# A change to a kernel

A Trainium2 kernel in Tile for eight cores. Each change is traced through the code before it is run; then its result is given, and at the end why.

## The inputs

From the reference program:

~~~python
kernel_name = 'mk_adaln_d1_jaxref_r8_ba7110'
~~~

The reference program's inputs, by name, type and shape, before any split over the cores:

~~~text
L0_attn_x: bfloat16 [1, 2048, 128]
L0_attn_w_qkv: bfloat16 [128, 16, 192]
L0_attn_w_out: bfloat16 [16, 64, 128]
L0_ffn_Wr: bfloat16 [8, 128]
L0_ffn_br: bfloat16 [8]
L0_ffn_W1: bfloat16 [8, 512, 128]
L0_ffn_b1: bfloat16 [8, 512]
L0_ffn_W2: bfloat16 [8, 128, 512]
L0_ffn_b2: bfloat16 [8, 128]
L0_c: bfloat16 [1, 128]
L0_wmod: bfloat16 [128, 768]
~~~

## The kernel

This version passes the check below.

~~~python
import concourse.bass as bass
import concourse.tile as tile
from concourse import mybir
F32 = mybir.dt.float32
BF = mybir.dt.bfloat16
ALU = mybir.AluOpType
ACT = mybir.ActivationFunctionType
AX = mybir.AxisListType
ET = mybir.EngineType
GROUPS = [list(range(8))]
SHARD8 = ("core_a", "core_b", "hbm")
T = 2048
EPS = 1e-5
QCHUNKS = [(0, 384), (384, 384), (768, 256), (1024, 256), (1280, 256), (1536, 256), (1792, 256)]
PIECES = [(0, 1024), (1024, 768), (1792, 256)]
WC = 1032
def input_shard_spec():
    return {
        "L0_ffn_W1": (SHARD8, None, None),
        "L0_ffn_W2": (SHARD8, None, None),
    }
def kernel(tc, ins, outs):
    nc = tc.nc
    x = ins["L0_attn_x"]
    wqkv = ins["L0_attn_w_qkv"]
    wout = ins["L0_attn_w_out"]
    Wr, br = ins["L0_ffn_Wr"], ins["L0_ffn_br"]
    W1, b1, W2, b2 = ins["L0_ffn_W1"], ins["L0_ffn_b1"], ins["L0_ffn_W2"], ins["L0_ffn_b2"]
    c_in, wmod = ins["L0_c"], ins["L0_wmod"]
    out = outs[0]
    NP = len(PIECES)
    with (
        tc.sbuf_pool(name="const", bufs=1) as cp,
        tc.sbuf_pool(name="work", bufs=2) as wp,
        tc.sbuf_pool(name="probs", bufs=4) as pp,
        tc.psum_pool(name="psS", bufs=2) as psS,
        tc.psum_pool(name="psO", bufs=1) as psO,
        tc.psum_pool(name="psM", bufs=3) as psM,
        tc.manual_schedule(engines={ET.PE, ET.DVE, ET.Activation, ET.Pool, ET.SP}),
    ):
        nc.scalar.preload_act_table_set("natural_log_exp_and_others")
        hall1 = cp.tile([128, 8, 64], BF, name="hall1")
        hall2 = cp.tile([128, 8, 128], BF, name="hall2")
        wall = cp.tile([128, 8, WC], BF, name="wall")
        orecv = [cp.tile([128, 8, n // 8], BF, name=f"orecv{i}") for i, (_, n) in enumerate(PIECES)]
        frecv = cp.tile([128, 8, 1], F32, name="frecv")
        yrecv = [cp.tile([n // 8, 8, 128], BF, name=f"yrecv{i}") for i, (_, n) in enumerate(PIECES)]
        xs0 = cp.tile([128, 4, 128], BF, name="xs0")
        xo1 = cp.tile([64, 128], BF, name="xo1")
        xo2 = cp.tile([128, 128], BF, name="xo2")
        cT = cp.tile([128, 1], BF, name="cT")
        wm = cp.tile([128, 768], BF, name="wm")
        wqn = cp.tile([128, 2, 3, 64], BF, name="wqn")
        nc.scalar.dma_start(out=xs0[:], in_=x[0, 0:512, :].rearrange("(p t) e -> p t e", t=4))
        nc.scalar.dma_start(out=cT[:], in_=c_in.rearrange("o p -> p o"))
        nc.scalar.dma_start(out=wm[:], in_=wmod[:, :])
        pid_sp = nc.sync.partition_id()
        nc.sync.dma_start(out=xo1[:], in_=x[0, bass.ds(pid_sp * 64 + 512, 64), :])
        nc.sync.dma_start(out=wqn[:].rearrange("e h s d -> e h (s d)"), in_=wqkv[:, bass.ds(pid_sp * 2, 2), :])
        nc.sync.dma_start(out=xo2[:], in_=x[0, bass.ds(pid_sp * 128 + 1024, 128), :])
        w1n = cp.tile([128, 4, 128], BF, name="w1n")
        nc.sync.dma_start(out=w1n[:], in_=W1[0].rearrange("(c p) d -> p c d", p=128))
        w2n = cp.tile([128, 512], BF, name="w2n")
        nc.sync.dma_start(out=w2n[:], in_=W2[0])
        b1o = cp.tile([128, 4], BF, name="b1o")
        b2o = cp.tile([128, 1], BF, name="b2o")
        with nc.allow_non_contiguous_dma(reason="one small bias vector, loaded once"):
            nc.sync.dma_start(out=b1o[:], in_=b1[bass.ds(pid_sp, 1), :].rearrange("o (c p) -> p (o c)", p=128))
            nc.sync.dma_start(out=b2o[:], in_=b2[bass.ds(pid_sp, 1), :].rearrange("o p -> p o"))
        b1z = cp.tile([128, 128], BF, name="b1z")
        nc.sync.dma_start(out=b1z[0:32, :], in_=b1.rearrange("e (c p) -> (e c) p", p=128))
        wrn = cp.tile([8, 128], BF, name="wrn")
        nc.sync.dma_start(out=wrn[:], in_=Wr[:, :])
        brn = cp.tile([1, 8], BF, name="brn")
        nc.sync.dma_start(out=brn[:], in_=br[:].unsqueeze(0))
        b2n = cp.tile([8, 128], BF, name="b2n")
        nc.sync.dma_start(out=b2n[:], in_=b2[:, :])
        xown = []
        for i, (t0, n) in enumerate(PIECES):
            t = cp.tile([n // 8, 128], BF, name=f"xown{i}")
            nc.sync.dma_start(out=t[:], in_=x[0, bass.ds(pid_sp * (n // 8) + t0, n // 8), :])
            xown.append(t)
        wo = cp.tile([128, 8, 128], BF, name="wo")
        nc.sync.dma_start(out=wo[:], in_=wout.rearrange("(r h) d e -> (h d) r e", h=2))
        zer = cp.tile([128, 512], BF, name="zer")
        nc.vector.memset(zer[:], 0.0)
        epsc = cp.tile([128, 1], F32, name="epsc")
        nc.vector.memset(epsc[:], EPS)
        mhalf = cp.tile([128, 1], F32, name="mhalf")
        nc.vector.memset(mhalf[:], -0.5)
        onesf = cp.tile([128, 128], F32, name="onesf")
        nc.vector.memset(onesf[:], 1.0)
        v = cp.tile([128, 16, 2, 65], BF, name="v")
        nc.vector.memset(v[:, :, :, 64:65], 1.0)
        identf = cp.tile([128, 128], F32, name="identf")
        nc.gpsimd.affine_select(out=identf[:], in_=onesf[:], compare_op=ALU.is_equal, fill=0.0,
                                base=0, pattern=[[1, 128]], channel_multiplier=-1)
        ident = cp.tile([128, 128], BF, name="ident")
        nc.gpsimd.tensor_copy(ident[:], identf[:])
        wq = cp.tile([128, 3, 2, 64], BF, name="wq")
        mod = cp.tile([128, 6], F32, name="mod")
        sc1 = cp.tile([128, 2], F32, name="sc1")
        gate = cp.tile([128, 2], F32, name="gate")
        sg = cp.tile([128, 1], F32, name="sg")
        sil = cp.tile([128, 1], F32, name="sil")
        sil2 = cp.tile([128, 2], BF, name="sil2")
        def warm(k, cols=512):
            w = psM.tile([128, 512], F32, name="warm", tag="m")
            for j in range(k):
                nc.tensor.matmul(w[:, 0:cols], lhsT=zer[:, 0:128], rhs=zer[:, 0:cols], start=True, stop=True)
        def gates():
            gmag = cp.tile([128, 2], F32, name="gmag")
            gsgn = cp.tile([128, 2], F32, name="gsgn")
            nc.vector.scalar_tensor_tensor(out=gmag[:], in0=mod[:, 2::3], scalar=-1.0, in1=mod[:, 2::3],
                                           op0=ALU.mult, op1=ALU.max)
            nc.vector.tensor_scalar(gsgn[:], mod[:, 2::3], 0.0, 2.0, op0=ALU.is_ge, op1=ALU.mult)
            nc.vector.tensor_scalar_max(gmag[:], gmag[:], 0.25)
            nc.vector.scalar_tensor_tensor(out=gate[:], in0=gsgn[:], scalar=-1.0, in1=gmag[:],
                                           op0=ALU.add, op1=ALU.mult)
        qT = cp.tile([128, T], BF, name="qT")
        kT = cp.tile([128, T], BF, name="kT")
        h0 = cp.tile([128, 512], BF, name="h0")
        hown1 = cp.tile([128, 64], BF, name="hown1")
        hown2 = cp.tile([128, 128], BF, name="hown2")
        def hsrc(c):
            if c == 0:
                return [h0[:]], [h0[:, t * 128:(t + 1) * 128] for t in range(4)]
            if c == 1:
                return [hall1[:]], [hall1[:, 2 * t:2 * t + 2, :].rearrange("e r p -> e (r p)") for t in range(4)]
            r0 = 4 * (c - 2)
            return [hall2[:, r0:r0 + 4, :]], [hall2[:, r0 + t, :] for t in range(4)]
        def evac(eng, o, i):
            if eng == "a":
                nc.scalar.copy(o, i)
            else:
                nc.vector.tensor_copy(o, i)
        def kq_mm(c, w):
            ps = psM.tile([128, 512], F32, name="psqk", tag="m")
            hs = hsrc(c)[0]
            for k, h in enumerate(hs):
                n = 512 // len(hs)
                nc.tensor.matmul(ps[:, k * n:(k + 1) * n], lhsT=wq[:, w, :, :].rearrange("e h d -> e (h d)"), rhs=h,
                                 start=True, stop=True)
            return ps
        def v_mm(c):
            psv = psM.tile([128, 4, 2, 64], F32, name="psv", tag="m")
            for t in range(4):
                nc.tensor.matmul(psv[:, t, :, :].rearrange("p h d -> p (h d)"), lhsT=hsrc(c)[1][t],
                                 rhs=wq[:, 2, :, :].rearrange("e h d -> e (h d)"), start=True, stop=True)
            return psv
        def kqv(c, engs="vvv"):
            cs = slice(c * 512, (c + 1) * 512)
            ps = kq_mm(c, 1)
            yield
            evac(engs[0], kT[:, cs], ps[:])
            ps = kq_mm(c, 0)
            yield
            evac(engs[1], qT[:, cs], ps[:])
            ps = v_mm(c)
            yield
            evac(engs[2], v[:, c * 4:(c + 1) * 4, :, 0:64], ps[:])
        wown = cp.tile([128, WC], BF, name="wown")
        w2g = cp.tile([128, 512], BF, name="w2g")
        nb1T = cp.tile([128, 32], F32, name="nb1T")
        wrT = cp.tile([128, 8], F32, name="wrT")
        wog = cp.tile([128, 8, 128], BF, name="wog")
        brB = cp.tile([128, 8], F32, name="brB")
        gB = cp.tile([128, 2, 128], F32, name="gB")
        b2z = cp.tile([128, 128], BF, name="b2z")
        cz = cp.tile([128, 128], BF, name="cz")
        cy = cp.tile([128, 128], BF, name="cy")
        desc8 = cp.tile([128, 8], F32, name="desc8")
        ohT = cp.tile([128, 128], BF, name="ohT")
        def late_constants():
            nc.gpsimd.memset(b1z[32:64, :], 0.0)
            nc.gpsimd.memset(b1z[64:128, :], 0.0)
            nc.gpsimd.memset(b2z[:], 0.0)
            nc.gpsimd.memset(cz[:], 0.0)
            nc.gpsimd.memset(cy[:], 0.0)
            nc.gpsimd.memset(ohT[:], 0.0)
            nc.gpsimd.memset(wown[:, 1024:WC], 0.0)
            for e in range(8):
                nc.gpsimd.memset(desc8[:, e:e + 1], float(8 - e))
        def weights(cc):
            nc.vector.tensor_scalar_mul(w2g[:], w2n[:], gate[:, 1:2])
            psw = psM.tile([128, 4, 128], BF, name="psw1", tag="m")
            for k in range(4):
                nc.tensor.transpose(psw[:, k, :], w1n[:, k, :], ident[:])
            yield
            nc.vector.tensor_copy(wown[:, 0:512], psw[:].rearrange("p a b -> p (a b)"))
            psw = psM.tile([128, 4, 128], BF, name="psw2", tag="m")
            for k in range(4):
                nc.tensor.transpose(psw[:, k, :], w2g[:, k * 128:(k + 1) * 128], ident[:])
            yield
            nc.vector.tensor_copy(wown[:, 512:1024], psw[:].rearrange("p a b -> p (a b)"))
            yield
            psc = psM.tile([128, 1], F32, name="psc", tag="m")
            for k in range(4):
                nc.tensor.matmul(psc[:], lhsT=wown[:, 512 + k * 128:512 + (k + 1) * 128], rhs=b1o[:, k:k + 1],
                                 start=(k == 0), stop=(k == 3))
            yield
            nc.vector.scalar_tensor_tensor(out=wown[:, 1024:1025], in0=b2o[:], scalar=gate[:, 1:2], in1=psc[:],
                                           op0=ALU.mult, op1=ALU.add)
            yield
            inc = cc.remote_dma_broadcast_einops(wall[:], wown[:], remote_sem=cc.sems[0], repeat="R p f -> S p R f")
            cc.wait_inc(cc.sems[0], inc, acquire=[wall[:]])
        def tables():
            dgs = []
            for g in range(2):
                dg = wp.tile([128, 128], F32, name="dg", tag="dg")
                nc.gpsimd.tensor_scalar_mul(dg[:], identf[:], gate[:, g:g + 1])
                dgs.append(dg)
            yield
            yield
            psg = psM.tile([128, 2, 128], F32, name="psg", tag="m")
            for g in range(2):
                nc.tensor.matmul(psg[:, g, :], lhsT=onesf[:], rhs=dgs[g][:], start=True, stop=True)
            yield
            nc.vector.tensor_copy(gB[:], psg[:])
            psb = psM.tile([128, 64], BF, name="psb", tag="m")
            nc.tensor.transpose(psb[:, 0:32], b1z[0:32, :], ident[0:32, 0:32])
            nc.tensor.transpose(psb[:, 32:40], wrn[:], ident[0:8, 0:8])
            yield
            nc.gpsimd.tensor_tensor(out=b2z[0:8, :], in0=b2n[:], in1=gB[0:8, 1, :], op=ALU.mult)
            nc.gpsimd.tensor_tensor(out=wog[:], in0=wo[:], in1=gB[:, 0, :].unsqueeze(1).to_broadcast([128, 8, 128]),
                                    op=ALU.mult)
            nc.vector.tensor_scalar_mul(nb1T[:], psb[:, 0:32], -1.0)
            nc.vector.tensor_copy(wrT[:], psb[:, 32:40])
            brf = cp.tile([1, 8], F32, name="brf")
            nc.vector.tensor_copy(brf[:], brn[:])
            yield
            psr = psM.tile([128, 8], F32, name="psbr", tag="m")
            nc.tensor.matmul(psr[:], lhsT=onesf[0:1, :], rhs=brf[:], start=True, stop=True)
            yield
            nc.vector.tensor_copy(brB[:], psr[:])
        def constants_T():
            pst = psM.tile([8, 128], BF, name="pscz", tag="m")
            nc.tensor.transpose(pst[:], wall[:, :, 1024], ident[:])
            nc.gpsimd.tensor_copy(cy[0:8, :], b2z[0:8, :])
            yield
            nc.vector.tensor_copy(cz[0:8, :], pst[:])
            nc.gpsimd.tensor_copy(cy[0:4, :], cz[0:4, :])
        rinv = cp.tile([128, 16, 2], F32, name="rinv")
        oT = cp.tile([128, T], BF, name="oT")
        def chunk_units(q0, n):
            kd, nt = q0 // 128, n // 128
            segs = [(kd + i, i, nt - i) for i in range(nt)] + [(j, 0, nt) for j in range(kd)]
            units, u, used = [], [], 0
            for (j, t0, w) in segs:
                while w:
                    k = min(w, 4 - used)
                    u.append((j, used * 128, t0, k))
                    used, t0, w = used + k, t0 + k, w - k
                    if used == 4:
                        units.append((u, 512))
                        u, used = [], 0
            if u:
                units.append((u, used * 128))
            return units
        steps = []
        for ci, (q0, n) in enumerate(QCHUNKS):
            us = chunk_units(q0, n)
            for ui, (u, used) in enumerate(us):
                steps.append((ci, u, used, ui == 0, ui == len(us) - 1))
        S, P, ACC = {}, {}, {}
        def qk(i):
            ci, u, used, _, _ = steps[i]
            s = psS.tile([128, 2, 512], F32, name="s", tag="S")
            for (j, so, t0, w) in u:
                for h in range(2):
                    hs = slice(h * 64, h * 64 + 64)
                    q0 = QCHUNKS[ci][0] + t0 * 128
                    nc.tensor.matmul(s[:, h, so:so + w * 128], lhsT=kT[hs, j * 128:(j + 1) * 128],
                                     rhs=qT[hs, q0:q0 + w * 128], start=True, stop=True)
            S[i] = s
        def ex(i):
            ci, u, used, _, _ = steps[i]
            p = pp.tile([128, 2, 512], BF, name="p", tag="p")
            nc.scalar.activation(p[:, :, 0:used], S[i][:, :, 0:used], ACT.Exp, scale=0.125)
            for (j, so, t0, w) in u:
                if j == QCHUNKS[ci][0] // 128 + t0:
                    nc.gpsimd.affine_select(out=p[:, :, so:so + 128], in_=p[:, :, so:so + 128],
                                            compare_op=ALU.is_ge, fill=0.0, base=0,
                                            pattern=[[0, 2], [1, 128]], channel_multiplier=-1)
            P[i] = p
        def pv(i):
            ci, u, used, fst, lst = steps[i]
            nt = QCHUNKS[ci][1] // 128
            if fst:
                ACC[ci] = psO.tile([128, 3, 2, 65], F32, name="acc", tag="acc")
            acc = ACC[ci]
            mms = [(j, so + (t - t0) * 128, t, h) for (j, so, t0, w) in u for t in range(t0, t0 + w) for h in range(2)]
            for k, (j, o, t, h) in enumerate(mms):
                nc.tensor.matmul(acc[:, t, h, :], lhsT=P[i][:, h, o:o + 128], rhs=v[:, j, h, :],
                                 start=fst and k == 0, stop=lst and k == len(mms) - 1, skip_group_check=True)
        def normalise(ci):
            q0, n = QCHUNKS[ci]
            nt, k0 = n // 128, q0 // 128
            on = wp.tile([128, 3, 2, 64], BF, name="on", tag="on")
            nc.vector.reciprocal(rinv[:, k0:k0 + nt, :], ACC[ci][:, 0:nt, :, 64])
            nc.vector.tensor_tensor(out=on[:, 0:nt], in0=ACC[ci][:, 0:nt, :, 0:64],
                                    in1=rinv[:, k0:k0 + nt, :].unsqueeze(3).to_broadcast([128, nt, 2, 64]), op=ALU.mult)
            return on
        def out_T(ci, on):
            q0, n = QCHUNKS[ci]
            nt = n // 128
            pst = psM.tile([128, 3, 128], BF, name="psto", tag="m")
            for t in range(nt):
                nc.tensor.transpose(pst[:, t, :], on[:, t, :, :].rearrange("p h d -> p (h d)"), ident[:])
            yield
            nc.vector.tensor_copy(oT[:, q0:q0 + n], pst[:, 0:nt, :].rearrange("p t q -> p (t q)"))
        def a2a(cc, i):
            t0, n = PIECES[i]
            inc = cc.remote_dma_broadcast_einops(
                orecv[i][:], oT[:, t0:t0 + n].rearrange("p (s f) -> p s f", s=8),
                remote_sem=cc.sems[1 + 2 * i], rearrange="R p S f -> S p R f")
            cc.wait_inc(cc.sems[1 + 2 * i], inc, acquire=[orecv[i][:]])
        def result(cc, i, y):
            m = PIECES[i][1] // 8
            inc = cc.remote_dma_broadcast_einops(yrecv[i][:], y[0:m, :], remote_sem=cc.sems[2 + 2 * i],
                                                 repeat="R p e -> S p R e")
            cc.wait_inc(cc.sems[2 + 2 * i], inc, acquire=[yrecv[i][:]])
        def store(i):
            t0, n = PIECES[i]
            return nc.sync.dma_start(out=out[0, t0:t0 + n, :].rearrange("(r p) e -> p r e", r=8), in_=yrecv[i][:])
        def outproj(i, psx):
            m = PIECES[i][1] // 8
            nc.tensor.matmul(psx[0:m, :], lhsT=ident[0:m, 0:m], rhs=xown[i][:], start=True, stop=False)
            for r in range(8):
                nc.tensor.matmul(psx[0:m, :], lhsT=orecv[i][:, r, :], rhs=wog[:, r, :], start=False, stop=(r == 7))
        def ln2_stats(i, psx, tail):
            m = PIECES[i][1] // 8
            st = wp.tile([128, 6], F32, name="st2", tag="st2")
            mv = wp.tile([128, 2], F32, name="mv2", tag="mv2")
            rs = wp.tile([128, 1], F32, name="rs2", tag="rs2")
            nc.vector.bn_stats(st[0:m, :], psx[0:m, :])
            nc.vector.bn_aggr(mv[0:m, :], st[0:m, :])
            if tail:
                nc.scalar.activation(rs[0:m, :], mv[0:m, 1:2], ACT.Ln, bias=epsc[0:m, :])
                nc.scalar.activation(rs[0:m, :], rs[0:m, :], ACT.Exp, scale=-0.5)
            else:
                vr = wp.tile([128, 1], F32, name="vr2", tag="vr2")
                nc.gpsimd.tensor_scalar_add(vr[0:m, :], mv[0:m, 1:2], EPS)
                nc.gpsimd.tensor_tensor(out=rs[0:m, :], in0=vr[0:m, :], in1=mhalf[0:m, 0:1], op=ALU.pow)
            return mv, rs
        def ln2_norm(i, m, src, mv, rs):
            xn = wp.tile([128, 128], F32, name="xn2", tag="xn2")
            nc.vector.tensor_scalar(xn[0:m, :], src, mv[0:m, 0:1], rs[0:m, 0:1], op0=ALU.subtract, op1=ALU.mult)
            return xn
        def route(m, psl, st, dts):
            lg = wp.tile([128, 8], F32, name="lg", tag="lg")
            nc.vector.tensor_add(lg[0:m, :], psl[0:m, :], brB[0:m, :])
            mx = wp.tile([128, 2], F32, name="mx", tag="mx")
            nc.vector.reduce_max(mx[0:m, 0:1], lg[0:m, :], axis=AX.X)
            yield
            sc = wp.tile([128, 8], F32, name="sc", tag="sc")
            nc.vector.scalar_tensor_tensor(out=sc[0:m, :], in0=lg[0:m, :], scalar=mx[0:m, 0:1], in1=desc8[0:m, :],
                                           op0=ALU.is_ge, op1=ALU.mult)
            nc.vector.reduce_max(mx[0:m, 1:2], sc[0:m, :], axis=AX.X)
            yield
            for dt in dts:
                oh = wp.tile([128, 8], dt, name="oh", tag=f"oh{dt}")
                nc.vector.tensor_scalar(oh[0:m, :], sc[0:m, :], mx[0:m, 1:2], None, op0=ALU.is_equal)
                st["oh", dt] = oh
        def front(cc, i, st, dts, dense=False):
            m = PIECES[i][1] // 8
            a2a(cc, i)
            yield
            yield
            if dense:
                yield
            psx = psM.tile([128, 128], F32, name="psx", tag="m")
            outproj(i, psx)
            if not dense:
                yield
            x2 = cp.tile([m, 128], F32, name=f"x2_{i}")
            mv, rs = ln2_stats(i, psx, False)
            nc.vector.tensor_copy(x2[:], psx[0:m, :])
            if not dense:
                yield
                yield
            xn = ln2_norm(i, m, x2[:], mv, rs)
            yield
            pst = psM.tile([128, 128], F32, name="pst2", tag="m")
            nc.tensor.transpose(pst[:, 0:m], xn[0:m, :], identf[0:m, 0:m])
            if not dense:
                yield
            h2f = wp.tile([128, 128], F32, name="h2f", tag="h2f")
            nc.vector.tensor_scalar(h2f[:, 0:m], pst[:, 0:m], sc1[:, 1:2], mod[:, 3:4], op0=ALU.mult, op1=ALU.add)
            h2 = cp.tile([128, m], BF, name=f"h2_{i}")
            nc.gpsimd.tensor_copy(h2[:], h2f[:, 0:m])
            yield
            psl = psM.tile([128, 8], F32, name="psl", tag="m")
            nc.tensor.matmul(psl[0:m, :], lhsT=h2f[:, 0:m], rhs=wrT[:], start=True, stop=True)
            st.update(x2=x2, h2=h2, m=m, route=route(m, psl, st, dts))
        def piece(cc, i, st):
            m, h2, prev = st["m"], st["h2"], st["x2"]
            def zmm(e):
                zt = psM.tile([128, 4, m], F32, name="psz", tag="m")
                for k in range(4):
                    nc.tensor.matmul(zt[:, k, :], lhsT=wall[:, e, k * 128:(k + 1) * 128], rhs=h2[:], start=True, stop=True)
                return zt
            z = zmm(0)
            yield
            hz, y = {}, {}
            for e in range(10):
                if e < 3:
                    next(st["route"], None)
                if e < 8:
                    hz[e] = wp.tile([128, 4, m], BF, name="hz", tag="hz")
                    nc.vector.tensor_tensor(out=hz[e][:], in0=z[:], in1=nb1T[:, e * 4:(e + 1) * 4].unsqueeze(2)
                                            .to_broadcast([128, 4, m]), op=ALU.max)
                if e >= 2:
                    f = e - 2
                    ya = wp.tile([128, 128], F32, name="ya", tag="ya")
                    nc.vector.scalar_tensor_tensor(out=ya[0:m, :], in0=y[f][0:m, :], scalar=st["oh", F32][0:m, f:f + 1],
                                                   in1=prev[0:m, :], op0=ALU.mult, op1=ALU.add)
                    prev = ya
                if e < 7:
                    z = zmm(e + 1)
                if 1 <= e <= 8:
                    f = e - 1
                    y[f] = psM.tile([128, 128], F32, name="psy", tag="m")
                    for k in range(4):
                        nc.tensor.matmul(y[f][0:m, :], lhsT=hz[f][:, k, :], rhs=wall[:, f, 512 + k * 128:512 + (k + 1) * 128],
                                         start=(k == 0), stop=(k == 3))
                if e == 8:
                    pso = psM.tile([8, m], F32, name="psoT", tag="m")
                    nc.tensor.matmul(pso[:], lhsT=st["oh", BF][0:m, :], rhs=ident[0:m, 0:m], start=True, stop=True)
                yield
            nc.vector.tensor_copy(ohT[0:8, :], pso[:])
            yield
            psk = psM.tile([128, 128], F32, name="pscon", tag="m")
            nc.tensor.matmul(psk[0:m, :], lhsT=ohT[:], rhs=cz[:], start=True, stop=True)
            yield
            yo = wp.tile([128, 128], BF, name="yo", tag="yo")
            nc.vector.tensor_add(yo[0:m, :], psk[0:m, :], prev[0:m, :])
            keep["A"] = yo
        def frontB(cc, ci, on, st):
            run(out_T(ci, on))
            yield from front(cc, 1, st, (BF,), dense=True)
            yield
            run(st["route"])
        class Moe:
            def __init__(self, m, ytile, table):
                self.m, self.y = m, ytile
                self.z, self.hz = {}, {}
                self.table = table
            def bias(self, e, n, pool, tag, dve=False):
                shape = [128, n * 4, self.m] if tag != "S" else [128, 1024 // self.m, self.m]
                self.z[e] = pool.tile(shape, F32, name="zl", tag=tag)
                if not dve:
                    nc.tensor.matmul(self.z[e][:, 0:n * 4, :], lhsT=b1z[:], rhs=ident[:, e * 4:(e + n) * 4].unsqueeze(2)
                                     .to_broadcast([128, n * 4, self.m]), start=True, stop=False, skip_group_check=True)
            def zz(self, e, n, h2, dve=False):
                for j in range(n * 4):
                    f = e * 4 + j
                    nc.tensor.matmul(self.z[e][:, j, :], lhsT=wall[:, f // 4, (f % 4) * 128:(f % 4 + 1) * 128],
                                     rhs=h2[:], start=dve, stop=dve or j == n * 4 - 1, skip_group_check=True)
            def act(self, e, n, dve=False):
                self.hz[e] = cp.tile([128, n * 4, self.m], BF, name=f"hz{self.m}_{e}")
                src = self.z[e][:, 0:n * 4, :]
                if dve:
                    nc.vector.tensor_tensor(out=self.hz[e][:], in0=src, in1=nb1T[:, e * 4:(e + n) * 4].unsqueeze(2)
                                            .to_broadcast([128, n * 4, self.m]), op=ALU.max)
                else:
                    nc.scalar.activation(self.hz[e][:], src, ACT.Relu)
            def bias_y(self):
                nb, ne = self.y.shape[1], self.y.shape[2]
                for b in range(nb):
                    nc.tensor.matmul(self.y[:, b], lhsT=self.table[:], rhs=ident[:, b * ne:(b + 1) * ne].unsqueeze(2)
                                     .to_broadcast([128, ne, self.m]), start=True, stop=False, skip_group_check=True)
            def yy(self, e, n):
                ne = self.y.shape[2]
                for f in range(e, e + n):
                    for k in range(4):
                        nc.tensor.matmul(self.y[:, f // ne, f % ne, :], lhsT=wall[:, f, 512 + k * 128:512 + (k + 1) * 128],
                                         rhs=self.hz[e][:, (f - e) * 4 + k, :], start=False, stop=(k == 3),
                                         skip_group_check=True)
        def spread(psb, m, oh):
            nb, ne = psb.shape[1], psb.shape[2]
            for e in range(8):
                nc.tensor.matmul(psb[:, e // ne, e % ne, :], lhsT=oh[0:m, e:e + 1].to_broadcast([m, 128]), rhs=ident[0:m, 0:m],
                                 start=True, stop=True)
        def range_check(safe):
            g1 = cp.tile([128, 32], F32, name="rc1")
            g2 = cp.tile([128, 32], F32, name="rc2")
            ri = rinv[:].rearrange("p a b -> p (a b)")
            nc.vector.tensor_scalar(g1[:], ri, 1e-18, None, op0=ALU.is_ge)
            nc.vector.scalar_tensor_tensor(out=g2[:], in0=ri, scalar=1e18, in1=g1[:], op0=ALU.is_le, op1=ALU.mult)
            nc.vector.tensor_reduce(out=safe[:], in_=g2[:], op=ALU.min, axis=AX.X)
        def again():
            def tl(shape, name, dt=F32):
                return cp.tile(shape, dt, name="f" + name)
            def block(t, i):
                return t[:, bass.ds(i * 128, 128)]
            hA, res = tl([128, T], "hA", BF), tl([128, 16, 128], "res")
            nc.gpsimd.tensor_copy(hA[:, 0:512], h0[:])
            nc.gpsimd.tensor_copy(hA[:, 512:1024], hall1[:].rearrange("e r p -> e (r p)"))
            nc.gpsimd.tensor_copy(hA[:, 1024:2048], hall2[:].rearrange("e r p -> e (r p)"))
            nc.gpsimd.memset(res[:], 0.0)
            ahead, dist, q0 = tl([128, 128], "ahead"), tl([128, 1], "dist"), tl([128, 1], "q0")
            nc.gpsimd.iota(ahead[:], pattern=[[1, 128]], base=0, channel_multiplier=-1, allow_small_or_imprecise_dtypes=True)
            wq1, wo1 = tl([128, 3, 64], "wq1", BF), tl([64, 128], "wo1", BF)
            hb, qs, ks, vs = tl([128, 128], "hb", BF), tl([64, 128], "qs", BF), tl([64, 128], "ks", BF), tl([128, 65], "vs", BF)
            sm, pf, pb, pT = tl([128, 128], "sm"), tl([128, 128], "pf"), tl([128, 128], "pb", BF), tl([128, 128], "pT", BF)
            m1, mx, nm, rl = tl([128, 1], "m1"), tl([128, 1], "mx"), tl([128, 1], "nm"), tl([128, 1], "rl")
            acc, on1, oT1 = tl([128, 65], "acc"), tl([128, 64], "on1", BF), tl([64, 128], "oT1", BF)
            def scores(kb):
                nc.gpsimd.tensor_copy(ks[:], block(kT[0:64, :], kb))
                ps = psM.tile([128, 128], F32, name="fs", tag="m")
                nc.tensor.matmul(ps[:], lhsT=qs[:], rhs=ks[:], start=True, stop=True)
                nc.vector.tensor_scalar(sm[:], ahead[:], dist[:, 0:1], 0.0, op0=ALU.add, op1=ALU.is_gt)
                nc.vector.scalar_tensor_tensor(out=sm[:], in0=sm[:], scalar=-2.3e38, in1=ps[:], op0=ALU.mult, op1=ALU.add)
                nc.gpsimd.tensor_scalar_add(dist[:], dist[:], 128.0)
            with tc.For_i(0, 16, 1) as hd:
                nc.sync.dma_start(out=wq1[:].rearrange("e s d -> e (s d)"), in_=wqkv[:, bass.ds(hd, 1), :].squeeze(1))
                nc.sync.dma_start(out=wo1[:], in_=wout[bass.ds(hd, 1), :, :].squeeze(0))
                nc.gpsimd.tensor_tensor(out=wo1[:], in0=wo1[:], in1=gB[0:64, 0, :], op=ALU.mult)
                nc.gpsimd.memset(q0[:], 0.0)
                with tc.For_i(0, 16, 1) as t:
                    nc.gpsimd.tensor_copy(hb[:], block(hA, t))
                    ps = psM.tile([128, 3, 128], F32, name="fqkv", tag="m")
                    for w in range(2):
                        nc.tensor.matmul(ps[0:64, w, :], lhsT=wq1[:, w, :], rhs=hb[:], start=True, stop=True)
                    nc.tensor.matmul(ps[:, 2, 0:64], lhsT=hb[:], rhs=wq1[:, 2, :], start=True, stop=True)
                    nc.scalar.copy(block(qT[0:64, :], t), ps[0:64, 0, :])
                    nc.scalar.copy(block(kT[0:64, :], t), ps[0:64, 1, :])
                    nc.scalar.copy(v[:, bass.ds(t, 1), 0, 0:64], ps[:, 2, 0:64].unsqueeze(1))
                with tc.For_i(0, 16, 1) as qt:
                    nc.gpsimd.tensor_copy(qs[:], block(qT[0:64, :], qt))
                    nc.gpsimd.memset(mx[:], -3e38)
                    nc.gpsimd.memset(acc[:], 0.0)
                    nc.gpsimd.tensor_copy(dist[:], q0[:])
                    with tc.For_i(0, 16, 1) as kb:
                        scores(kb)
                        nc.vector.reduce_max(m1[:], sm[:], axis=AX.X)
                        nc.vector.tensor_max(mx[:], mx[:], m1[:])
                    nc.gpsimd.tensor_scalar_mul(nm[:], mx[:], -0.125)
                    nc.gpsimd.tensor_copy(dist[:], q0[:])
                    with tc.For_i(0, 16, 1) as kb:
                        scores(kb)
                        nc.scalar.activation(pb[:], sm[:], ACT.Exp, bias=nm[:], scale=0.125)
                        pst = psM.tile([128, 128], BF, name="fpt", tag="m")
                        nc.tensor.transpose(pst[:], pb[:], ident[:])
                        nc.scalar.copy(pT[:], pst[:])
                        nc.gpsimd.tensor_copy(vs[:], v[:, bass.ds(kb, 1), 0, :].squeeze(1))
                        pso = psM.tile([128, 65], F32, name="fpo", tag="m")
                        nc.tensor.matmul(pso[:], lhsT=pT[:], rhs=vs[:], start=True, stop=True)
                        nc.vector.tensor_add(acc[:], acc[:], pso[:])
                    nc.vector.reciprocal(rl[:], acc[:, 64:65])
                    nc.vector.tensor_scalar(on1[:], acc[:, 0:64], rl[:, 0:1], None, op0=ALU.mult)
                    pst = psM.tile([64, 128], BF, name="fot", tag="m")
                    nc.tensor.transpose(pst[:], on1[:], ident[:])
                    nc.scalar.copy(oT1[:], pst[:])
                    ps = psM.tile([128, 128], F32, name="fpr", tag="m")
                    nc.tensor.matmul(ps[:], lhsT=oT1[:], rhs=wo1[:], start=True, stop=True)
                    rq = res[:, bass.ds(qt, 1), :].squeeze(1)
                    nc.vector.tensor_add(rq, ps[:], rq)
                    nc.gpsimd.tensor_scalar_add(q0[:], q0[:], -128.0)
            x2, xr = tl([128, 128], "x2"), tl([128, 128], "xr", BF)
            hf, h2 = tl([128, 128], "hf"), tl([128, 128], "h2", BF)
            we, ne, se, hz = tl([128, 1024], "we", BF), tl([128, 4], "ne"), tl([128, 128], "se", BF), tl([128, 4, 128], "hz", BF)
            oh, yo = tl([128, 1], "oh"), tl([128, 128], "yo", BF)
            st, mv, vr = tl([128, 6], "st"), tl([128, 2], "mv"), tl([128, 1], "vr")
            with tc.For_i(0, 16, 1) as qt:
                nc.sync.dma_start(out=xr[:], in_=x[0, bass.ds(qt * 128, 128), :])
                nc.vector.tensor_add(x2[:], xr[:], res[:, bass.ds(qt, 1), :].squeeze(1))
                nc.vector.bn_stats(st[:], x2[:])
                nc.vector.bn_aggr(mv[:], st[:])
                nc.scalar.activation(vr[:], mv[:, 1:2], ACT.Ln, bias=epsc[:])
                nc.scalar.activation(vr[:], vr[:], ACT.Exp, scale=-0.5)
                nc.vector.tensor_scalar(pf[:], x2[:], mv[:, 0:1], vr[:, 0:1], op0=ALU.subtract, op1=ALU.mult)
                pst = psM.tile([128, 128], F32, name="fxt", tag="m")
                nc.tensor.transpose(pst[:], pf[:], identf[:])
                nc.vector.tensor_scalar(hf[:], pst[:], sc1[:, 1:2], mod[:, 3:4], op0=ALU.mult, op1=ALU.add)
                nc.scalar.copy(h2[:], hf[:])
                psl = psM.tile([128, 8], F32, name="fpl", tag="m")
                nc.tensor.matmul(psl[:], lhsT=hf[:], rhs=wrT[:], start=True, stop=True)
                so = {}
                run(route(128, psl, so, (F32,)))
                with tc.For_i(0, 8, 1) as e:
                    nc.gpsimd.tensor_copy(we[:], wall[:, bass.ds(e, 1), 0:1024].squeeze(1))
                    nc.gpsimd.tensor_copy(ne[:], nb1T[:, bass.ds(e * 4, 4)])
                    nc.gpsimd.tensor_copy(oh[:], so["oh", F32][:, bass.ds(e, 1)])
                    nc.gpsimd.tensor_copy(se[:], ident[:, bass.ds(e, 1)].to_broadcast([128, 128]))
                    z = psM.tile([128, 4, 128], F32, name="fz", tag="m")
                    for k in range(4):
                        nc.tensor.matmul(z[:, k, :], lhsT=we[:, k * 128:(k + 1) * 128], rhs=h2[:], start=True, stop=True)
                    nc.vector.tensor_tensor(out=hz[:], in0=z[:], in1=ne[:].unsqueeze(2).to_broadcast([128, 4, 128]), op=ALU.max)
                    y = psM.tile([128, 128], F32, name="fy", tag="m")
                    for k in range(4):
                        nc.tensor.matmul(y[:], lhsT=hz[:, k, :], rhs=we[:, 512 + k * 128:512 + (k + 1) * 128],
                                         start=(k == 0), stop=False)
                    nc.tensor.matmul(y[:], lhsT=se[:], rhs=cz[:], start=False, stop=True)
                    nc.vector.scalar_tensor_tensor(out=x2[:], in0=y[:], scalar=oh[:, 0:1], in1=x2[:], op0=ALU.mult, op1=ALU.add)
                nc.scalar.copy(yo[:], x2[:])
                nc.sync.dma_start(out=out[0, bass.ds(qt * 128, 128), :], in_=yo[:])
        def run(g):
            for _ in g:
                pass
        with tc.collective(replica_groups=GROUPS,
                           shared_outs=[hall1[:], hall2[:], wall[:], frecv[:]] + [t[:] for t in orecv] + [t[:] for t in yrecv],
                           sems=4 + 2 * NP) as cc:
            warm(8)
            nc.scalar.activation(sg[:], cT[:], ACT.Exp, scale=-1.0)
            st = cp.tile([128, 6, 6], F32, name="st")
            mv = cp.tile([128, 6, 2], F32, name="mv")
            rs = cp.tile([128, 6], F32, name="rs")
            xn = cp.tile([128, 6, 128], BF, name="xn")
            nc.vector.memset(mv[:, 4, :], 1.0)
            tiles = [(xs0[:, t, :], 128) for t in range(4)] + [(xo1[:], 64), (xo2[:], 128)]
            def bst(t):
                nc.vector.bn_stats(st[0:tiles[t][1], t, :], tiles[t][0])
            def bag(t):
                nc.vector.bn_aggr(mv[0:tiles[t][1], t, :], st[0:tiles[t][1], t, :])
            def rsq(a, b):
                nc.scalar.activation(rs[:, a:b], mv[:, a:b, 1], ACT.Ln, bias=epsc[:])
                nc.scalar.activation(rs[:, a:b], rs[:, a:b], ACT.Exp, scale=-0.5)
            def norm(t):
                xt, np_ = tiles[t]
                nc.vector.tensor_scalar(xn[0:np_, t, :], xt, mv[0:np_, t, 0:1], rs[0:np_, t:t + 1],
                                        op0=ALU.subtract, op1=ALU.mult)
            def modulate(o, i):
                nc.vector.tensor_scalar(o, i, sc1[:, 0:1], mod[:, 0:1], op0=ALU.mult, op1=ALU.add)
            def share(sem, hh, own):
                inc = cc.remote_dma_broadcast_einops(hh[:], own[:], remote_sem=sem, repeat="R p f -> S p R f")
                cc.wait_inc(sem, inc, acquire=[hh[:]])
            bst(0)
            bst(1)
            nc.vector.tensor_scalar_add(sg[:], sg[:], 1.0)
            bst(2)
            nc.vector.reciprocal(sg[:], sg[:])
            bst(3)
            nc.vector.tensor_mul(sil[:], sg[:], cT[:])
            bag(0)
            bag(1)
            nc.vector.tensor_copy(sil2[:, 0:1], sil[:])
            bag(2)
            bag(3)
            nc.vector.tensor_sub(sil2[:, 1:2], sil[:], sil2[:, 0:1])
            bst(4)
            rsq(0, 4)
            bag(4)
            rsq(4, 5)
            nc.gpsimd.tensor_copy(wq[:].rearrange("e s h d -> e h s d"), wqn[:])
            psm = psM.tile([128, 6, 2], F32, name="psmod", tag="m")
            for j in range(6):
                nc.tensor.matmul(psm[:, j, :], lhsT=wm[:, j * 128:(j + 1) * 128], rhs=sil2[:], start=True, stop=True)
            warm(3, 256)
            pst = [psO.tile([128, 2, 128], BF, name="pst", tag="acc"), psS.tile([128, 2, 128], BF, name="pstb", tag="S")]
            pso = psM.tile([128, 64], BF, name="pso", tag="m")
            norm(0)
            norm(1)
            mod2 = cp.tile([128, 6, 2], F32, name="mod2")
            nc.vector.tensor_copy(mod2[:], psm[:])
            nc.gpsimd.tensor_scalar(xn[0:64, 4, :], xo1[:], mv[0:64, 4, 0:1], rs[0:64, 4:5], op0=ALU.subtract, op1=ALU.mult)
            nc.vector.tensor_add(mod[:], mod2[:, :, 0], mod2[:, :, 1])
            norm(2)
            nc.vector.tensor_scalar_add(sc1[:], mod[:, 1::3], 1.0)
            norm(3)
            nc.tensor.transpose(pst[0][:, 0, :], xn[:, 0, :], ident[:])
            nc.tensor.transpose(pst[0][:, 1, :], xn[:, 1, :], ident[:])
            nc.tensor.transpose(pso[:], xn[0:64, 4, :], ident[0:64, 0:64])
            nc.tensor.transpose(pst[1][:, 0, :], xn[:, 2, :], ident[:])
            nc.tensor.transpose(pst[1][:, 1, :], xn[:, 3, :], ident[:])
            modulate(hown1[:], pso[:])
            share(cc.sems[1 + 2 * NP], hall1, hown1)
            hv = h0[:].rearrange("e (p t) -> e t p", t=4)
            modulate(hv[:, 0:2, :], pst[0][:])
            nc.scalar.activation(hv[:, 2:4, :], pst[1][:], ACT.Identity, bias=mod[:, 0:1], scale=sc1[:, 0:1])
            warm(3)
            psq = kq_mm(0, 0)
            psk = kq_mm(0, 1)
            bst(5)
            bag(5)
            rsq(5, 6)
            nc.vector.tensor_copy(qT[:, 0:384], psq[:, 0:384])
            nc.scalar.copy(kT[:, 0:256], psk[:, 0:256])
            nc.vector.tensor_copy(qT[:, 384:512], psq[:, 384:512])
            nc.scalar.copy(kT[:, 256:512], psk[:, 256:512])
            warm(3, 256)
            qk(0)
            psk1 = kq_mm(1, 1)
            norm(5)
            pso2 = psM.tile([128, 128], BF, name="pso2", tag="m")
            nc.tensor.transpose(pso2[:], xn[:, 5, :], ident[:])
            nc.vector.tensor_copy(kT[:, 512:1024], psk1[:])
            modulate(hown2[:], pso2[:])
            late_constants()
            share(cc.sems[2 + 2 * NP], hall2, hown2)
            keep = {}
            def early(i):
                if i == 0:
                    psq1 = kq_mm(1, 0)
                    keep["v0"] = v_mm(0)
                    warm(2)
                    nc.vector.tensor_copy(qT[:, 512:1024], psq1[:])
                if i == 1:
                    keep["v1"] = v_mm(1)
                    nc.vector.tensor_copy(v[:, 4:8, :, 0:64], keep["v1"][:])
                    gates()
            N = len(steps)
            first = {ci: min(i for i in range(N) if steps[i][0] == ci) for ci in range(len(QCHUNKS))}
            G2, G3 = kqv(2), kqv(3)
            plan = [(first[1], weights(cc)), (first[2] + 3, tables()), (first[2], G2),
                    (first[3] + 3, constants_T()), (first[4], G3)]
            need = {3: G2, 4: G2, 5: G3, 6: G3}
            finished = set()
            side = []
            stC = {}
            stB = {}
            def step(g):
                try:
                    next(g)
                    return True
                except StopIteration:
                    finished.add(id(g))
                    if g in side:
                        side.remove(g)
                    return False
            late, todo = [], []
            stA = {}
            def frontA():
                yield from front(cc, 0, stA, (F32, BF))
                side.append(piece(cc, 0, stA))
            for i in range(N):
                ex(i)
                if i == 1:
                    nc.scalar.copy(v[:, 0:4, :, 0:64], keep["v0"][:])
                if i + 1 < N:
                    g = need.get(steps[i + 1][0])
                    while steps[i + 1][3] and g is not None and id(g) not in finished:
                        step(g)
                    qk(i + 1)
                early(i)
                for p in [p for p in plan if p[0] <= i]:
                    plan.remove(p)
                    side.append(p[1])
                for g in list(side):
                    step(g)
                if i >= 1:
                    todo.append(i - 1)
                    if not (i >= 2 and steps[i - 2][4]):
                        for k in todo:
                            pv(k)
                        todo = []
                    if steps[i - 1][4]:
                        ci = steps[i - 1][0]
                        on = normalise(ci)
                        plan.append((i + 2, out_T(ci, on)))
                        done = QCHUNKS[ci][0] + QCHUNKS[ci][1]
                        if sum(PIECES[0]) == done:
                            late.append((i + 3, frontA()))
                        if sum(PIECES[1]) == done:
                            plan.pop()
                            late.append((i + 1, frontB(cc, ci, on, stB)))
                for p in list(late):
                    if p[0] <= i and not step(p[1]):
                        late.remove(p)
            for k in todo + [N - 1]:
                pv(k)
            on = normalise(steps[N - 1][0])
            while side or late or plan:
                side += [g for (_, g) in plan]
                plan = []
                for g in list(side):
                    step(g)
                for p in list(late):
                    if not step(p[1]):
                        late.remove(p)
            m, mB = PIECES[2][1] // 8, PIECES[1][1] // 8
            yB = psS.tile([128, 2, 4, 128], F32, name="yB", tag="S")
            B = Moe(mB, yB[:, :, :, 0:mB], cy)
            E = [0, 4, 1, 5, 2, 6, 3, 7]
            def zB(e):
                B.bias(e, 1, psM, "m", dve=e < 4)
                B.zz(e, 1, stB["h2"], dve=e < 4)
            zB(0)
            zB(4)
            run(out_T(steps[N - 1][0], on))
            a2a(cc, 2)
            result(cc, 0, keep["A"])
            store(0)
            B.act(0, 1, dve=True)
            B.act(4, 1)
            B.bias_y()
            psx = psO.tile([128, 128], F32, name="psxl", tag="acc")
            psbB = psS.tile([128, 2, 4, 128], F32, name="psbB", tag="S")
            ohBB = cp.tile([128, 2, 4, mB], BF, name="ohBB")
            for k in range(2, 8):
                zB(E[k])
                B.act(E[k], 1, dve=E[k] < 4)
                B.yy(E[k - 2], 1)
                if k == 4:
                    spread(psbB[:, :, :, 0:mB], mB, stB["oh", BF])
                if k == 5:
                    nc.scalar.copy(ohBB[:], psbB[:, :, :, 0:mB])
            outproj(2, psx)
            mv2, rs2 = ln2_stats(2, psx, True)
            B.yy(E[6], 1)
            B.yy(E[7], 1)
            ymB = cp.tile([128, 2, 4, mB], BF, name="ymB")
            nc.vector.tensor_tensor(out=ymB[:, 0], in0=yB[:, 0, :, 0:mB], in1=ohBB[:, 0], op=ALU.mult)
            xn2 = ln2_norm(2, m, psx[0:m, :], mv2, rs2)
            x2 = cp.tile([m, 128], F32, name="x2_2")
            nc.scalar.copy(x2[:], psx[0:m, :])
            nc.vector.tensor_tensor(out=ymB[:, 1], in0=yB[:, 1, :, 0:mB], in1=ohBB[:, 1], op=ALU.mult)
            pst2 = psM.tile([128, 128], F32, name="pst2l", tag="m")
            nc.tensor.transpose(pst2[:, 0:m], xn2[0:m, :], identf[0:m, 0:m])
            C = Moe(m, psS.tile([128, 2, 16, m], F32, name="yC", tag="S")[:, 0:1, 0:8, :], b2z)
            C.bias(0, 2, psM, "m")
            C.bias(2, 2, psS, "S")
            h2 = cp.tile([128, m], BF, name="h2_2")
            nc.vector.tensor_scalar(h2[:], pst2[:, 0:m], sc1[:, 1:2], mod[:, 3:4], op0=ALU.mult, op1=ALU.add)
            h2f = wp.tile([128, 128], F32, name="h2f", tag="h2f")
            nc.scalar.activation(h2f[:, 0:m], pst2[:, 0:m], ACT.Identity, bias=mod[:, 3:4], scale=sc1[:, 1:2])
            C.bias(4, 2, psO, "acc")
            psfB = psM.tile([128, 128], F32, name="psfB", tag="m")
            for e in range(8):
                nc.tensor.matmul(psfB[0:mB, :], lhsT=ymB[:, e // 4, e % 4, :], rhs=ident[:], start=(e == 0), stop=(e == 7))
            yoB = wp.tile([128, 128], BF, name="yo", tag="yo")
            nc.vector.tensor_add(yoB[0:mB, :], psfB[0:mB, :], stB["x2"][:])
            result(cc, 1, yoB)
            store(1)
            safe = cp.tile([128, 1], F32, name="safe")
            range_check(safe)
            inc = cc.remote_dma_broadcast_einops(frecv[:], safe[:], remote_sem=cc.sems[3 + 2 * NP], repeat="R p f -> S p R f")
            cc.wait_inc(cc.sems[3 + 2 * NP], inc, acquire=[frecv[:]])
            C.zz(0, 2, h2)
            C.act(0, 2)
            psl = psM.tile([128, 8], F32, name="psll", tag="m")
            nc.tensor.matmul(psl[0:m, :], lhsT=h2f[:, 0:m], rhs=wrT[:], start=True, stop=True)
            C.zz(2, 2, h2)
            C.act(2, 2)
            C.zz(4, 2, h2)
            C.act(4, 2)
            C.bias(6, 2, psM, "m")
            C.zz(6, 2, h2)
            C.act(6, 2)
            C.bias_y()
            run(route(m, psl, stC, (BF,)))
            oh = stC["oh", BF]
            C.yy(0, 2)
            psb = psM.tile([128, 1, 8, m], F32, name="psohB", tag="m")
            spread(psb, m, oh)
            C.yy(2, 2)
            C.yy(4, 2)
            C.yy(6, 2)
            ohB = cp.tile([128, 8, m], BF, name="ohB")
            ym = cp.tile([128, 8, m], BF, name="ym")
            psf = psM.tile([128, 128], F32, name="psfl", tag="m")
            nc.vector.tensor_copy(ohB[:], psb[:, 0])
            nc.vector.tensor_tensor(out=ym[:], in0=C.y[:, 0], in1=ohB[:], op=ALU.mult)
            for e in range(8):
                nc.tensor.matmul(psf[0:m, :], lhsT=ym[:, e, :], rhs=ident[:], start=(e == 0), stop=(e == 7))
            allsafe = cp.tile([128, 1], F32, name="allsafe")
            nc.vector.tensor_reduce(out=allsafe[:], in_=frecv[:, :, 0], op=ALU.min, axis=AX.X)
            yo = wp.tile([128, 128], BF, name="yo", tag="yo")
            nc.vector.tensor_add(yo[0:m, :], psf[0:m, :], x2[:])
            result(cc, 2, yo)
            store(2)
            psn = psM.tile([1, 1], F32, name="psn", tag="m")
            nc.tensor.matmul(psn[:], lhsT=allsafe[:], rhs=onesf[:, 0:1], start=True, stop=True)
            nsafe = cp.tile([1, 1], mybir.dt.int32, name="nsafe")
            nc.vector.tensor_copy(nsafe[:], psn[:])
        count = nc.values_load(nsafe[0:1, 0:1], min_val=0, max_val=128)
        with tc.If(count < 128, preferred_fallthrough_block=False):
            again()
~~~

## The check

Each version is built for the chip and then run in the instruction-level simulator with its race detector on. The run must end, and the outputs must be finite and agree with the reference within bounds. A version can fail by a data race, a semaphore race, a deadlock, NaN or inf, wrong values, a read of memory that it has not written, or a refusal by the build. The simulator fills memory that was never written with NaN and refuses most reads of bytes that still belong to an earlier tile. Tile gives a tile its slot at its first write; tiles of one tag take their slots in the order in which the code first writes them, while other ready work may be reordered; a deadlock over slots is found when the kernel is built. The race detector takes semaphore waits and drains, with what follows from them, as order. Queue order serves between TensorE's matmuls and transposes, except in the row-tile case below; on another engine it does not order a compute instruction's write after an earlier compute instruction's read, whatever the distance. It also counts as data races, when nothing orders them, two engines on one PSUM bank and 32-partition quadrant, reads included; two matmuls from different row tiles of one tiling mode into one bank and quadrant; and two Pool instructions in which different Q7 cores both read or both write the same 16 partitions, the cores being counted from each operand's start partition. A wait on an engine's compute instruction covers its earlier compute instructions. Most reads of SBUF or PSUM bytes last written under another tensor's name are refused, padding included.

## Change 1, to the kernel above

~~~diff
--- before.py
+++ after.py
@@ -339,9 +339,7 @@
                 nc.scalar.activation(rs[0:m, :], mv[0:m, 1:2], ACT.Ln, bias=epsc[0:m, :])
                 nc.scalar.activation(rs[0:m, :], rs[0:m, :], ACT.Exp, scale=-0.5)
             else:
-                vr = wp.tile([128, 1], F32, name="vr2", tag="vr2")
-                nc.gpsimd.tensor_scalar_add(vr[0:m, :], mv[0:m, 1:2], EPS)
-                nc.gpsimd.tensor_tensor(out=rs[0:m, :], in0=vr[0:m, :], in1=mhalf[0:m, 0:1], op=ALU.pow)
+                nc.gpsimd.tensor_scalar(rs[0:m, :], mv[0:m, 1:2], EPS, -0.5, op0=ALU.add, op1=ALU.pow)
             return mv, rs
         def ln2_norm(i, m, src, mv, rs):
             xn = wp.tile([128, 128], F32, name="xn2", tag="xn2")
@@ -754,7 +752,7 @@
                             late.append((i + 3, frontA()))
                         if sum(PIECES[1]) == done:
                             plan.pop()
-                            late.append((i + 1, frontB(cc, ci, on, stB)))
+                            plan.append((i + 1, frontB(cc, ci, on, stB)))
                 for p in list(late):
                     if p[0] <= i and not step(p[1]):
                         late.remove(p)
@@ -792,11 +790,12 @@
                 zB(E[k])
                 B.act(E[k], 1, dve=E[k] < 4)
                 B.yy(E[k - 2], 1)
+                if k == 6:
+                    outproj(2, psx)
                 if k == 4:
                     spread(psbB[:, :, :, 0:mB], mB, stB["oh", BF])
                 if k == 5:
                     nc.scalar.copy(ohBB[:], psbB[:, :, :, 0:mB])
-            outproj(2, psx)
             mv2, rs2 = ln2_stats(2, psx, True)
             B.yy(E[6], 1)
             B.yy(E[7], 1)
@@ -816,6 +815,12 @@
             h2f = wp.tile([128, 128], F32, name="h2f", tag="h2f")
             nc.scalar.activation(h2f[:, 0:m], pst2[:, 0:m], ACT.Identity, bias=mod[:, 3:4], scale=sc1[:, 1:2])
             C.bias(4, 2, psO, "acc")
+            C.zz(0, 2, h2)
+            C.act(0, 2)
+            psl = psM.tile([128, 8], F32, name="psll", tag="m")
+            nc.tensor.matmul(psl[0:m, :], lhsT=h2f[:, 0:m], rhs=wrT[:], start=True, stop=True)
+            C.zz(2, 2, h2)
+            C.act(2, 2)
             psfB = psM.tile([128, 128], F32, name="psfB", tag="m")
             for e in range(8):
                 nc.tensor.matmul(psfB[0:mB, :], lhsT=ymB[:, e // 4, e % 4, :], rhs=ident[:], start=(e == 0), stop=(e == 7))
@@ -823,16 +828,6 @@
             nc.vector.tensor_add(yoB[0:mB, :], psfB[0:mB, :], stB["x2"][:])
             result(cc, 1, yoB)
             store(1)
-            safe = cp.tile([128, 1], F32, name="safe")
-            range_check(safe)
-            inc = cc.remote_dma_broadcast_einops(frecv[:], safe[:], remote_sem=cc.sems[3 + 2 * NP], repeat="R p f -> S p R f")
-            cc.wait_inc(cc.sems[3 + 2 * NP], inc, acquire=[frecv[:]])
-            C.zz(0, 2, h2)
-            C.act(0, 2)
-            psl = psM.tile([128, 8], F32, name="psll", tag="m")
-            nc.tensor.matmul(psl[0:m, :], lhsT=h2f[:, 0:m], rhs=wrT[:], start=True, stop=True)
-            C.zz(2, 2, h2)
-            C.act(2, 2)
             C.zz(4, 2, h2)
             C.act(4, 2)
             C.bias(6, 2, psM, "m")
@@ -841,6 +836,10 @@
             C.bias_y()
             run(route(m, psl, stC, (BF,)))
             oh = stC["oh", BF]
+            safe = cp.tile([128, 1], F32, name="safe")
+            range_check(safe)
+            inc = cc.remote_dma_broadcast_einops(frecv[:], safe[:], remote_sem=cc.sems[3 + 2 * NP], repeat="R p f -> S p R f")
+            cc.wait_inc(cc.sems[3 + 2 * NP], inc, acquire=[frecv[:]])
             C.yy(0, 2)
             psb = psM.tile([128, 1, 8, m], F32, name="psohB", tag="m")
             spread(psb, m, oh)
~~~

### Trace

1. Hunks in order:
- `ln2_stats`, non-tail: two Pool instructions and tile `vr2` become one Pool `tensor_scalar` (add, then pow), `mv[0:m,1:2]` to `rs[0:m,:]`.
- `frontB` joins `plan` instead of `late`. This touches psM tiles psto, psx, pst2, psl and the send of `orecv[1]`.
- `outproj(2, psx)` moves into the B loop at k == 6 (psO tag `acc`, `orecv[2]`).
- `C.zz/act(0)`, psll and `C.zz/act(2)` move before psfB, which swaps psll and psfB in tag `m`.
- `range_check` and the `frecv` send and wait (sem 3+2·NP = 9) move after `route`.

2. Does the Pool instruction have legal operands? `mv` and `rs` are fp32 SBUF tiles starting at partition 0, and the scalars are immediates. No PSUM is involved. Pool already runs a two-op `tensor_scalar` (xn[0:64,4]) and `ALU.pow` in `tensor_tensor`; pow inside `tensor_scalar` on Pool is not printed elsewhere, and the Trainium skill does not list pow by instruction. That leaves some build risk. The value is (var+EPS)^-0.5, the same function as before. `mv` comes from `bn_aggr` over the same m rows, and `ln2_norm` reads the same `rs` rows. `mhalf` merely becomes unused.

3. When does `frontB` run? Units per chunk are 2,4,4,5,6,7,8, so N = 36 and chunk 5 ends at step 27. At i=28, `pv(27)` and `normalise(5)` are issued; `plan.pop()` removes the just-added `out_T`, and the new append follows it, so it survives. At i=29 it enters `side` and steps before that trip's PV block. Its `on` was written by DVE at 28. `out_T(3)` and `out_T(4)` entered at 17 and 23, so all of oT[1024:1792] is written before `a2a(cc, 1)`.

4. Can psM's three slots jam? `frontA` steps at 13 to 21, so `piece` starts at 22, e=0 is trip 23 and e=9 is trip 32. `piece` precedes `frontB` in `side`. Trip 29 (e=6): z6 and y4 are read, z7 and y5 are written, then psto is written and evacuated in the same step. Trip 31 writes y7 and pso. Trip 32 reads y7, and `frontB` writes and reads psx. Trip 33 reads pso, then pst2 is written and read. Trip 34 writes psk and psl; trip 35 reads psk in `yo`, then psl in `route`. Three tiles are never exceeded, and every third-previous tile has its reads already issued. The relative order inside tag `m` is that of the old `late` call; only PV, in psO, moved around it. `stB` is complete at trip 35, before Moe B.

5. Does the early `outproj` block something it needs? `a2a(cc, 2)` is issued before the loop and needs only the DVE evacuation from `run(out_T(...))`. PE may wait at k=6 for `orecv[2]`, but no core's send waits on that PE point. psx takes the sole psO slot after `normalise` read acc. Its group is alone in its bank: `start=True` on the identity matmul and then eight adds. `yB` and z lie in other tiles. `ln2_stats` still follows it. This closes.

6. Tail slots of tag `m`: pst2l, z0, psll, psfB, z6, psohB, psfl, psn. psfB takes over from pst2l, read by `h2` and `h2f`. z6 follows z0, read by `C.act(0, 2)`. psohB follows psll, whose reader is the `tensor_add` in `run(route(...))`, printed before `spread(psb...)`. psfl follows psfB, read by the yoB add. psn follows z6, read by `C.act(6, 2)`. No first write waits on a later read. Under a free list the same releases suffice.

7. Are the moved C operands ready? `h2` and `h2f` are written before `C.bias(4, ...)`; z0 and z2 got their bias matmuls before that. z2 uses 256 fp32 of its first bank, and `zz` adds there without `start`. In tag S, z2 and later yC replace yB and psbB, read by both ymB products and `ohBB`. Neither read depends on the moved lines. PE then reaches psfB after `C.zz(2)`, while ymB needs only work already issued, so no cycle arises. `result(1)` merely becomes later.

8. Range check: `rinv` is finished by the last `normalise`. `safe` is written before its send. The send and the wait on sem 9 move together, and `allsafe` still reads `frecv` after the acquire. Every core sends before its own wait, so `result(cc, 2)` behind it cannot close a cross-core cycle. Sem 6 of `result(2)` is different.

9. No fault follows from the printed lines. The riskiest access is psohB replacing psll, closed by `run(route(m, psl, stC, (BF,)))` standing before `spread`. The residual doubt is a build refusal of Pool pow in `tensor_scalar`. The forecast is a pass.

Verdict before the run: it passes the check (chance of passing: 76 in 100).

### Result

The version was refused by the build.

~~~text
AssertionError: tensor_scalar on nc.gpsimd: op0=add and op1=pow must each be one of bypass, add, subtract, mult, max, min, is_equal, is_gt, is_ge, is_le, is_lt, the Pool engine's TENSOR_SCALAR op set (neuron-cc: NCC_IXCG966 "Instruction engine check failed (Pool)"; a bit-vector op pair is a Vector-engine-only form there, NCC_IBIR766). not_equal and the bit-vector ops run on nc.vector.tensor_scalar; divide, pow, mod and abs_max on neither engine's tensor_scalar
~~~

## Trying a fix

Steps 2 and 9 only doubted this; they did not find it. The build refuses `op0=add` with `op1=pow` on `nc.gpsimd`: `pow` is outside the Pool `tensor_scalar` set, and the message excludes it from the Vector form too. The change's fused line in the non-tail branch of `ln2_stats` sets it off, for pieces 0 and 1. A repair must take `pow` out of `tensor_scalar`; the earlier kernel ran it in `tensor_tensor` against `mhalf`, which is still written. Adding EPS into `rs` and raising `rs` in place keeps the removal of `vr2`. No other printed `tensor_scalar` uses `pow`.

~~~diff
--- before.py
+++ after.py
@@ -340,5 +340,6 @@
                 nc.scalar.activation(rs[0:m, :], rs[0:m, :], ACT.Exp, scale=-0.5)
             else:
-                nc.gpsimd.tensor_scalar(rs[0:m, :], mv[0:m, 1:2], EPS, -0.5, op0=ALU.add, op1=ALU.pow)
+                nc.gpsimd.tensor_scalar_add(rs[0:m, :], mv[0:m, 1:2], EPS)
+                nc.gpsimd.tensor_tensor(out=rs[0:m, :], in0=rs[0:m, :], in1=mhalf[0:m, 0:1], op=ALU.pow)
             return mv, rs
         def ln2_norm(i, m, src, mv, rs):
~~~

Both Pool forms built in the passing kernel, and the arithmetic is unchanged. The new point is the in-place `rs`: all operands start at partition 0, so each Q7 core stays on its own partitions, and Tile orders the second instruction after the first. No tile is added. The refusal came at build; the order of the moved `frontB`, `outproj` and C lines in tags `m`, `S` and `acc` shows no jam. A pass is likely. Chance of passing: 86 in 100.

The patched version passed the check.

The run confirms that the build accepts the split form and that the in-place `rs` passes; the patched version was not run on a chip. The patch cures the fault and adds no order beyond the data dependence. It gives up the single fused instruction but keeps the removal of `vr2`. The other moves passed together, none tested alone, and no other printed line needs mending.

## Why change 1 failed

The rule comes from the message: both ops of a Pool `tensor_scalar` must belong to a fixed set that leaves `pow` out, and the Vector engine's `tensor_scalar` does not take `pow` either. The rule concerns the instruction form, so the sound arithmetic did not help. Before change 1, an add through `tensor_scalar_add` and a power through `tensor_tensor` with `mhalf` kept these lines legal.

On a chip. The build refuses this version, so no program exists and nothing reaches a chip.

The trace in hindsight. Step 2 weighed the new form too lightly. It set `ALU.pow` in `tensor_tensor` beside the two-op `tensor_scalar` on `xn[0:64, 4, :]` and left the pairing as "some build risk"; step 9 then forecast a pass. Legality of an op in one instruction and of a two-op form with other ops does not add up to legality of the combination. The printed code gave a hint: its one Pool `tensor_scalar` with two ops uses `subtract` and `mult`, and the old lines spent a second instruction, the tile `vr2` and the constant `mhalf` on a power with a constant exponent.

Step 8 reaches a sound end, but its remark that every core sends before its own wait treats `cc.wait_inc` as blocking. By default it executes nothing, and later accesses of `frecv` wait. In step 5 the words "no core's send waits on that PE point" are too wide: they hold for the sends into `orecv[2]`, which is all that its conclusion needs, but the later send in `result(cc, 1, yoB)` needs `psfB`, which PE writes after that point. The other moves in the diff stand unchanged in the patched version.

To carry over. When a change writes or alters a Pool `tensor_scalar`, check each op against the set that Pool's `tensor_scalar` accepts; `pow` working in `tensor_tensor` does not carry over, and moving the `tensor_scalar` to the Vector engine does not make `pow` legal.
